# A change to a kernel

A Trainium2 kernel in raw Bass. Each change is traced through the code before it is run; then its result is given, and at the end why.

## The kernel

This version passes the check below. Parts that the changes do not touch are left out, as marked.

~~~python
import concourse.bass as bass
from concourse import mybir
from contextlib import ExitStack
def decoder_layer(nc: bass.Bass, d, out: bass.AP):
    fp32 = mybir.dt.float32
    fp32r = mybir.dt.float32r
    bf16 = mybir.dt.bfloat16
    u32 = mybir.dt.uint32
    ALU = mybir.AluOpType
    ACT = mybir.ActivationFunctionType
    AX = mybir.AxisListType
    ACROSS_MAX = bass.bass_isa.ReduceOp.max
    P = 128
    B, S, D = d["x"].shape
    TT = S // P
    CH = 512
    NC = S // CH
    TC = CH // P
    DA = D // P
    HALF = P // 2
    H1, HD1, NF = 16, 16, 64
    V1W = HD1 + 1
    PAIRS1 = H1 // 2
    WIN = 3 * 2 * V1W
    FIRST_SUMS = H1 // 2 + 2
    EPS_LN = 1e-5
    H2, HD2 = 8, 32
    DCP, SKV = d["ctxT"].shape[0], d["ctxT"].shape[2] // B
# ... lines 29 to 39 left out
    HK = H3 * HD3
    G = H3 * E3
    BLOCKS = [(c, j) for c in range(NC) for j in range(TC * (c + 1))]
    NB = len(BLOCKS)
    NEP = E3 * PAIRS3
    RING = 4
    LAG = 2
    SLOTS = 2
    MASKS = 4
    SUMMED = [(0, 0), (0, 1), (0, 2), (1, 0), (1, 1), (0, 3), (1, 2), (1, 3)]
    SUMMED += [(e, p) for e in range(2, E3) for p in range(PAIRS3)]
    LAST_OF = {e: max(n for n, (x, _) in enumerate(SUMMED) if x == e) for e in range(E3)}
    GW = G + H3
    ctx = ExitStack()
    with ctx:
        def sb(name, shape, dt=fp32):
            return ctx.enter_context(nc.sbuf_tensor(name, shape, dt))
        X = sb("X", [P, B, TT, D])
        WkT, WqT, WvT, WoT = (sb(n, [P, DA, D]) for n in ("WkT", "WqT", "WvT", "WoT"))
        W0 = sb("W0", [P, DA, H1 // DA * NF])
        W2q, W2o = sb("W2q", [P, DA, D]), sb("W2o", [P, DA, D])
        Wg = sb("Wg", [P, DA, 96])
# ... lines 62 to 64 left out
        wide_hi, wide_lo = (sb(n, [P, DA, S], fp32r) for n in ("wide_hi", "wide_lo"))
        cols = sb("cols", [P, 8])
        rows = sb("rows", [P, 3, D])
        const = sb("const", [P, 2 * P + 96 + G + E3])
# ... lines 69 to 74 left out
        neg = sb("neg", [P, 2, P], bf16)
        kblk = sb("kblk", [P, B, DA, 4 * SKV])
        vblk = sb("vblk", [P, B, K2C, WIDE2])
        xT = sb("xT", [P, DA, S])
# ... lines 79 to 84 left out
        shift = sb("shift", [P, 4, 1])
        top = sb("top", [P, 2, H1])
        rc = sb("rc", [P, 2, H1])
        N1_at = lambda k: min(max(0, k - 1), PAIRS1 - 3) * 2 * V1W
        REGION = 15968
        region = sb("region", [P, REGION])
        at = [0]
        def view(words):
            v = region[:, at[0]:at[0] + words]
            at[0] += words
            assert at[0] <= REGION, at
            return v
        W2k = view(2 * D)[0:DCP].rearrange("p (i n) -> p i n", i=2)
        W2v = view(2 * D)[0:DCP].rearrange("p (i n) -> p i n", i=2)
        ctxT = view(2 * B * SKV)[0:DCP].rearrange("p (i n) -> p i n", i=2)
        bv2 = view(D)
        neg_f = view(2 * P).rearrange("p (i s) -> p i s", i=2)
        at[0] = (TT - 1) * H1 * NF
        v2 = view(B * H2 * V2W)[0:SKV].rearrange("p (b h w) -> p b h w", b=B, h=H2)
        at[0] = 0
        E1 = view(TT * H1 * NF).rearrange("p (t n) -> p t n", t=TT)
        kqT = view(DA * S).rearrange("p (a s) -> p a s", a=DA)
        phi_all = view(2 * H1 * NF)
        phi = phi_all.rearrange("p (i n) -> p i n", i=2)
        kk = phi_all.rearrange("p (a s) -> p a s", a=DA)
        V1_all = view((TT - 1) * H1 * V1W + (PAIRS1 - 1) * 2 * V1W + WIN)
        V1 = V1_all[:, 0:TT * H1 * V1W].rearrange("p (t h w) -> p t h w", t=TT, h=H1)
        mk_all = view(TT * H1)
        mk = mk_all.rearrange("p (t h) -> p t h", t=TT)
        ak_all = view(TT * H1)
        ak = ak_all.rearrange("p (t h) -> p t h", t=TT)
        ak_top = view(H1)
        k_max = view(H1)
        N1w = view(PAIRS1 * WIN).rearrange("p (k w) -> p k w", k=PAIRS1)
        at[0] = 0
        N1T = view(CH)
        at[0] = 5 * 1024
        cx = view(2 * D).rearrange("p (i n) -> p i n", i=2)
        cxT = view(2 * DA * P).rearrange("p (i a s) -> p i a s", i=2, a=DA)
        phT = view(2 * H1 * NF).rearrange("p (i n) -> p i n", i=2)
        at[0] = 0
        V3 = view(TT * PAIRS3 * 3 * HD3).rearrange("p (t a k) -> p t a k", t=TT, a=PAIRS3)
        V3_heads = V3.rearrange("p t a (i k) -> p t a i k", i=3)[:, :, :, 0:3:2, :]
        V3_ones = V3[:, :, :, HD3:2 * HD3]
        oT = view(PAIRS3 * S).rearrange("p (a s) -> p a s", a=PAIRS3)
        shared = at[0]
        PT = view(RING * CH).rearrange("p (n s) -> p n s", n=RING)
        after = at[0]
        at[0] = shared
        g3, gw, one = (view(TT * G).rearrange("p (t h e) -> p t h e", t=TT, h=H3) for _ in range(3))
        gidx = view(TT * H3).rearrange("p (t h) -> p t h", t=TT)
        at[0] = after
        raw = view(2 * S).rearrange("p (i s) -> p i s", i=2)
        masks = raw.rearrange("p i s -> p (i s)").bitcast(bf16).rearrange("p (n s) -> p n s", n=MASKS)
# ... lines 139 to 149 left out
        hot_rows = nc.dram_tensor("hot_rows", (B, G, S), bf16, kind="Internal").ap()
        gate_rows = nc.dram_tensor("gate_rows", (B, H3, S), fp32, kind="Internal").ap()
        halves_kept = nc.dram_tensor("halves_kept", (2 * E3, 2, P, 4 * D), fp32, kind="Internal").ap()
        ps = ctx.enter_context(nc.psum_tensor("ps", [P, 8, CH], fp32))
        PER = dict(
# ... lines 155 to 170 left out
        sem = {n: ctx.enter_context(nc.semaphore(n)) for n in PER}
        (const_in, cols_in, rows_in, kv_in, side_in, wk_in, shift_made, x_next, front_in, later_in, w3_in, expert_in,
         v2_placed, stored, cleared, blocks_clear, casts, w3_hi, w3_lo, c2k_ps, c2v_ps, c2k_sb, c2v_sb, dve_step) = (
            ctx.enter_context(nc.semaphore(n)) for n in (
                "const_in", "cols_in", "rows_in", "kv_in", "side_in", "wk_in", "shift_made", "x_next", "front_in", "later_in",
                "w3_in", "expert_in", "v2_placed", "stored", "cleared", "blocks_clear", "casts", "w3_hi", "w3_lo",
                "c2k_ps", "c2v_ps", "c2k_sb", "c2v_sb", "dve_step"))
        rows_kept, gates_in = (ctx.enter_context(nc.semaphore(n)) for n in ("rows_kept", "gates_in"))
        x_in = [ctx.enter_context(nc.semaphore(f"x_in{i}")) for i in range(TT // 2)]
        mask_in = [ctx.enter_context(nc.semaphore(f"mask_in{i}")) for i in range(MASKS)]
        piece_kept, piece_in = ([ctx.enter_context(nc.semaphore(f"{n}{i}")) for i in range(SLOTS)]
                                for n in ("piece_kept", "piece_in"))
        block = ctx.enter_context(nc.Block())
        def until(eng, name, b, k):
            if b * PER[name] + k > 0:
                eng.wait_ge(sem[name], b * PER[name] + k)
        SETUP = 7
        LOADS_KV, LOADS_SIDE, LOADS_FRONT, LOADS_LATER = 3, 2, 3, 4
        N1_RUNS = [(0, 1, 0), (1, PAIRS1 - 1, 2 * V1W), (PAIRS1 - 1, PAIRS1, 4 * V1W)]
        PIECES = 2 * E3
        V2_RUNS = [(h, max(h * SKV, c * P), min((h + 1) * SKV, (c + 1) * P), c)
                   for c in range(K2C) for h in range(FIRST2[c], FIRST2[c] + HEADS2[c])]
        SPLIT_AT = (3, 8)
        ROUND_AT = {(5, 4): 0, (5, 6): 1, (5, 8): 2, (5, 10): 3, (6, 6): 4, (7, 6): 5}
        PARTS = [(p, c * CH, (c + 1) * CH) for p in range(PAIRS3) for c in range(NC)]
        PARTS[-1:] = [(PAIRS3 - 1, CH, CH + CH // 2), (PAIRS3 - 1, CH + CH // 2, S)]
        NORMALISED_AFTER = (0, 1, 4)
        STATS_AT = {3 * t + 6: t for t in range(TT)}
        APPLY_AT = {3 * t + 8: t for t in range(TT)}
        TURN_AT = {3 * t + 9: t for t in range(TT)}
        SQUARES_AT = {1: range(0, 2), 2: range(2, 6), 5: range(6, 10), 6: range(10, 14), 7: range(14, 16)}
        QUERIES_AT = {3: (0,), 4: (1,), 7: (2, 3)}
        OFFSET = (0, 10)
        VALUES_AT = OFFSET[1] + TT + 1
        LAST = VALUES_AT + TT
        GATES_AT, GATE_BANK = (VALUES_AT + 2, VALUES_AT + 5), (6, 5)
        SCORES = [(t, c) for t in range(TT) for c in range(t // TC + 1)]
        SCORES_AT = {3: (0, 1, 2), 4: (3, 4), 5: (5, 6), 6: (7, 8), 7: (9, 10), 8: (11,)}
        MAX_ROW_AT = 9
        PROJECT_AT = (3, 5, 7, 10)
        BY_SCALAR = 5
        SUM_BANK = (3, 7)
        MAX_BANKS = 3
        max_bank = lambda h, m: ((4, 5, 7) if h == 0 else (0, 1, 2))[m % MAX_BANKS]
        PROJECT_FIRST, SCORES_FIRST = 4 * TT, 5 * TT + 4
        ENDS = [sum(TC * (k + 1) for k in range(c + 1)) for c in range(NC)]
        def row_bank(b, a, t):
            return 7 if a else 3 if b else 2 + t % 2
        def due(s, lag):
            return [(a, s - OFFSET[a] - lag) for a in range(2) if 0 <= s - OFFSET[a] - lag < TT]
        def piece_used(eng, b, q):
            if q < E3:
                until(eng, "val_ps", b, (q + 1) * TT)
            else:
                until(eng, "mo_used", b, LAST_OF[q - E3] + 1)
        def piece_here(eng, b, q):
            if b == 0 and q < E3:
                until(eng, "piece_lo", 0, q + 1)
            else:
                eng.wait_ge(piece_in[q % SLOTS], 32 * ((b * PIECES + q - E3) // SLOTS + 1))
        @block.sync
        def _(sp):
# ... lines 233 to 238 left out
            for w, n in ((W2k, "W2k"), (W2v, "W2v"), (ctxT, "ctxT")):
                sp.dma_start(w, d[n]).then_inc(kv_in, 16)
            sp.dma_start(WkT[:, :, :], d["WkT"]).then_inc(wk_in, 16)
            sp.dma_start(cols[:, :], d["cols"]).then_inc(cols_in, 16)
            for w, n in ((bv2, "bv2"), (neg_f, "neg_f")):
                sp.dma_start(w, d[n]).then_inc(side_in, 16)
            sp.dma_start(rows[:, :, :], d["rows"]).then_inc(rows_in, 16)
            for w, n in ((W0, "W0"), (WvT, "WvT"), (WqT, "WqT")):
                sp.dma_start(w[:, :, :], d[n]).then_inc(front_in, 16)
            for w, n in ((WoT, "WoT"), (W2q, "W2q"), (W2o, "W2o"), (Wg, "Wg")):
                sp.dma_start(w[:, :, :], d[n]).then_inc(later_in, 16)
# ... lines 250 to 253 left out
            for h, r0, r1, c in V2_RUNS:
                w0 = (h - FIRST2[c]) * V2W
                sp.dma_start(vblk[r0 - c * P:r1 - c * P, :, c, w0:w0 + V2W],
                             v2[r0 - h * SKV:r1 - h * SKV, :, h, :]).then_inc(v2_placed, 16)
            sp.wait_ge(w3_lo, 1)
            sp.dma_start(expert[:, :], d["W3k"]).then_inc(w3_in, 16)
            sp.wait_ge(w3_lo, 2)
            def keep_rows(b):
                until(sp, "gT_a", b, 1)
                sp.dma_start(hot_rows[b], hot_T).then_inc(rows_kept, 16)
                sp.dma_start(gate_rows[b], gate_T).then_inc(rows_kept, 16)
            def fetch_piece(b, q):
                for half, w in enumerate((expert_hi, expert_lo)):
                    sp.dma_start(w[:, q % SLOTS, :].bitcast(fp32), halves_kept[q, half]
                                 ).then_inc(piece_in[q % SLOTS], 16)
            def fetch_mask(b, n):
                e, p = SUMMED[n]
                for i in range(2):
                    row = (2 * p + i) * E3 + e
                    sp.dma_start(masks[i * HALF:(i + 1) * HALF, n % MASKS, :],
                                 hot_rows[b, row:row + 1, :].broadcast_to([HALF, S])
                                 ).then_inc(mask_in[n % MASKS], 16)
# ... lines 276 to 326 left out
            def clear(what, value):
                pool.memset(what, value).then_inc(cleared, 1)
                cleared_so_far[0] += 1
                pool.wait_ge(cleared, cleared_so_far[0])
            clear(minus_half[:, :], -0.5)
            def piece_low(b, q):
                g = b * PIECES + q
                until(pool, "piece_hi", b, q + 1)
                pool.tensor_tensor(expert_lo[:, g % SLOTS, :], expert[:, :],
                                   expert_hi[:, g % SLOTS, :].bitcast(fp32), ALU.subtract
                                   ).then_inc(sem["piece_lo"], 1)
                until(pool, "piece_lo", b, q + 1)
            def queries_low(b, h):
                i, own = h % 2, HALF * (h % 2)
                until(pool, "qq_ready", b, 2 * h + 1)
                if h >= 2:
                    until(pool, "st_ps", b, (h - 1) * NB)
                pool.tensor_tensor(qx[i][own:own + HALF, :], raw[own:own + HALF, 0, :],
                                   qq[i][own:own + HALF, :].bitcast(fp32), ALU.subtract
                                   ).then_inc(sem["qx_ready"], 1)
                until(pool, "qx_ready", b, h + 1)
# ... lines 348 to 362 left out
                def add_bias(b, a, t):
                    until(pool, "xn_ready", b, a * TT + t + 1)
                    if b + a + t == 0:
                        pool.wait_ge(rows_in, 16)
                    pool.tensor_tensor(X[:, b, t, :], X[:, b, t, :], rows[:, 1 + a, :],
                                       ALU.add).then_inc(sem["bias_added"], 1)
                    until(pool, "bias_added", b, a * TT + t + 1)
                def norm_step(b, a, s):
                    if s < TT:
                        rstd_of(b, a, s)
                    if s and a < 2:
                        add_bias(b, a, s - 1)
# ... lines 375 to 432 left out
                def outputs_low(k):
                    p, c0, c1 = PARTS[k]
                    until(pool, "o_round", b, k + 1)
                    pool.tensor_tensor(o_lo(p)[:, c0:c1], oT[:, p, c0:c1], o_lo(p)[:, c0:c1].bitcast(fp32),
                                       ALU.subtract).then_inc(sem["o_lo_ready"], 1)
                    until(pool, "o_lo_ready", b, k + 1)
# ... lines 439 to 455 left out
        def _(act):
            def copy(dst, src, name):
                act.activation(dst, src, ACT.Copy).then_inc(sem[name], 1)
            def norm_apply(b, a, t):
                i, idx = t % 4, a * TT + t
                until(act, "shift_ready", b, idx + 1)
                if idx >= 2:
                    until(act, "xnT_ps", b, idx - 1)
                act.activation(xn[:, t % 2, :], X[:, b, t, :], ACT.Identity, bias=shift[:, i, 0:1],
                               scale=rstd[:, i, 0:1]).then_inc(sem["xn_ready"], 1)
            def norm_evac(b, a, t):
                until(act, "xnT_ps", b, a * TT + t + 1)
                if a == 2:
                    act.activation(wide_hi[:, :, t * P:(t + 1) * P],
                                   ps[:, 7, 0:D].rearrange("p (a s) -> p a s", a=DA), ACT.Copy)
                copy(xT[:, :, t * P:(t + 1) * P],
                     ps[:, row_bank(b, a, t), 0:D].rearrange("p (a s) -> p a s", a=DA), "xT_ready")
            def biased(dst, n, bank, col, ready, name, b):
                c, half = n // 2, n % 2
                until(act, ready, b, n + 1)
                act.activation(dst[:, half, c * CH:(c + 1) * CH], ps[:, bank + n % 2, :], ACT.Identity,
                               bias=cols[:, col + half:col + half + 1]).then_inc(sem[name], 1)
            def piece_high(b, q):
                g = b * PIECES + q
                act.wait_ge(expert_in, 16 * (g + 1))
                if SLOTS <= q < E3 + SLOTS:
                    piece_used(act, b, q - SLOTS)
                if q >= SLOTS:
                    act.wait_ge(piece_kept[q % SLOTS], 32 * (q // SLOTS))
                copy(expert_hi[:, g % SLOTS, :], expert[:, :], "piece_hi")
            for t in range(TT):
                if t < BY_SCALAR:
                    norm_apply(0, 0, t)
                if t:
                    norm_evac(0, 0, t - 1)
            norm_evac(0, 0, TT - 1)
            def cross_blocks(bb):
                for a in range(DA):
                    for h in range(4):
                        r, col = HD2 * h, (a * B + bb) * SKV
                        last = act.activation(kblk[r:r + HD2, bb, a, h * SKV:(h + 1) * SKV],
                                              ps[r:r + HD2, 7, col:col + SKV], ACT.Identity,
                                              bias=cols[r:r + HD2, 6 + a:7 + a])
                last.then_inc(c2k_sb, 1)
            act.wait_ge(cols_in, 16)
            act.wait_ge(blocks_clear, 2)
            act.wait_ge(c2k_ps, DA)
            for b in range(B):
                for n in range(2 * NC):
                    biased(kqT, n, 2, 2, "k_ps", "k_sb", b)
                until(act, "k_sb", b, 2 * NC)
                act.activation(kk, kqT, ACT.Square).then_inc(sem["kk_sb"], 1)
                for t in range(TT):
                    queries = QUERIES_AT.get(t, ())
                    for n in queries[:1]:
                        biased(kqT, n, 7 - n % 2, 0, "q_ps", "q_sb", b)
                    if t == TT - 1:
                        until(act, "ak_ready", b, 1)
                        act.activation(ak_all, ak_all, ACT.Exp).then_inc(sem["w_ready"], 1)
                    until(act, "fk_sub", b, t + 1)
                    act.activation(E1[:, t, :], E1[:, t, :], ACT.Exp).then_inc(sem["e_ready"], 1)
                    for n in queries[1:]:
                        biased(kqT, n, 7 - n % 2, 0, "q_ps", "q_sb", b)
                    if b == 0 and t < B:
                        cross_blocks(t)
                    if b == 0 and t in (0, 4):
                        i = t // 4
                        act.wait_ge(w3_in, 16 * (i + 1))
                        act.activation(W3_hi[:, i].rearrange("p a n -> p (a n)"), expert[:, :], ACT.Copy
                                       ).then_inc(w3_hi, 1)
                def gates(c):
                    until(act, "gate_ps", b, c + 1)
                    act.activation(g3[:, c * TC:(c + 1) * TC].rearrange("p t h e -> p (t h e)"),
                                   ps[:, GATE_BANK[c], 0:TC * G], ACT.Exp, scale=-1.0).then_inc(sem["gate_exp"], 1)
                def features_exp(a, t):
                    wide, scale = (H1 * NF, 1.0) if a == 0 else (K2, SCALE2)
                    until(act, "f_sub", b, a * TT + t + 1)
                    act.activation(phi[:, t % 2, 0:wide], phi[:, t % 2, 0:wide], ACT.Exp,
                                   scale=scale).then_inc(sem["f_exp"], 1)
                for s in range(LAST):
# ... lines 536 to 541 left out
                    for a, t in due(s, 1):
# ... lines 543 to 546 left out
                        if a == 0:
                            copy(phT[:, i, :], ps[:, 0:2, :].rearrange("p a s -> p (a s)"), "fT_sb")
                        else:
                            act.activation(phT[:, i, 0:CH], ps[:, 0, :], ACT.Copy)
                            copy(phT[0:K2L, i, CH:CH + P], ps[0:K2L, 1, 0:P], "fT_sb")
                    for a, t in due(s, 0):
                        if s != 1:
# ... lines 554 to 574 left out
                def qk_evac(p, n):
                    i, c = n // NC, n % NC
                    until(act, "qk_ps", b, p * 2 * NC + n + 1)
                    if p and n == 0:
                        until(act, "kst_ready", b, 4 * p)
                        until(act, "qx_ready", b, 2 * p)
                        until(act, "kx_ready", b, 2 * p)
                        until(act, "qq_ready", b, 4 * p)
                    act.activation(raw[:, i, c * CH:(c + 1) * CH], ps[:, 6, :], ACT.Copy,
                                   scale=(SCALE3, 1.0)[i]).then_inc(sem["qk_sb"], 1)
                def split(h, k):
                    i, own, oth = h % 2, HALF * (h % 2), HALF * (1 - h % 2)
                    if k == 0:
                        until(act, "qk_sb", b, (h // 2 + 1) * 2 * NC)
                        if h >= 2:
                            until(act, "st_ps", b, (h - 1) * NB)
                        copy(qq[i][own:own + HALF, :], raw[own:own + HALF, 0, :], "qq_ready")
                    elif k == 1:
                        copy(qq[i][oth:oth + HALF, :], raw[own:own + HALF, 0, :], "qq_ready")
                    else:
                        copy(kx[i][own:own + HALF, :], raw[own:own + HALF, 1, :], "kx_ready")
                def rounded(k):
                    p, c0, c1 = PARTS[k]
                    until(act, "oT_ready", b, k + 1)
                    copy(o_lo(p)[:, c0:c1], oT[:, p, c0:c1], "o_round")
                def spread_gates(p):
                    act.wait_ge(rows_kept, 32 * (b + 1))
                    until(act, "oT_ready", b, NC * p)
                    for i in range(2):
                        act.dma_start(gb[i * HALF:(i + 1) * HALF, :],
                                      gate_rows[b, 2 * p + i:2 * p + i + 1, :].broadcast_to([HALF, S])
                                      ).then_inc(gates_in, 16)
                def evacuate(h, c):
                    own, oth, cs = HALF * (h % 2), HALF * (1 - h % 2), slice(c * CH, (c + 1) * CH)
                    until(act, "av_used", b, h * NB + ENDS[c])
                    if h % 2 == 0 and h:
                        until(act, "oT_ready", b, (h // 2 - 1) * NC + c + 1)
                    copy(rden[own:own + HALF, cs], ps[oth:oth + HALF, SUM_BANK[c], :], "o_sb")
                    copy(oT[own:own + HALF, h // 2, cs], ps[own:own + HALF, SUM_BANK[c], :], "o_sb")
# ... lines 614 to 653 left out
        def _(dve):
            steps = [0]
            def step(ins):
                steps[0] += 1
                ins.then_inc(dve_step, 1)
                dve.wait_ge(dve_step, steps[0])
            def norm_stats(b, a, t):
                i, idx = t % 4, a * TT + t
                step(dve.bn_stats(st[:, t % 2, :], X[:, b, t, :]))
                if idx >= 4:
                    until(dve, "shift_ready", b, idx - 3)
                dve.bn_aggr(mv[:, i, :], st[:, t % 2, :]).then_inc(sem["var_ready"], 1)
            dve.memset(kblk[:, :, :, :], 0.0).then_inc(blocks_clear, 1)
            dve.memset(vblk[:, :, :, :], 0.0).then_inc(blocks_clear, 1)
            for t in range(TT):
# ... lines 669 to 671 left out
            for t in range(BY_SCALAR, TT):
                until(dve, "shift_ready", 0, t + 1)
                until(dve, "xn_ready", 0, t)
                until(dve, "xnT_ps", 0, t - 1)
                dve.tensor_scalar(xn[:, t % 2, :], X[:, 0, t, :], mv[:, t % 4, 0:1], rstd[:, t % 4, 0:1],
                                  ALU.subtract, ALU.mult).then_inc(sem["xn_ready"], 1)
            dve.wait_ge(const_in, 16)
            dve.wait_ge(side_in, 16 * LOADS_SIDE)
            dve.tensor_copy(ident_b[:, :], ident).then_inc(casts, 1)
            dve.tensor_copy(neg[:, :, :], neg_f).then_inc(casts, 1)
            step(dve.memset(v2[:, :, :, HD2:V2W], 1.0))
            for bb in range(B):
                dve.wait_ge(c2v_ps, bb + 1)
                dve.tensor_tensor(v2[:, bb, :, 0:HD2],
                                  ps[0:SKV, 6, bb * D:(bb + 1) * D].rearrange("p (h k) -> p h k", h=H2),
                                  bv2[0:SKV].rearrange("p (h k) -> p h k", h=H2),
                                  ALU.add).then_inc(c2v_sb, 1)
            for b in range(B):
                dve.memset(V1[:, :, :, HD1:V1W], 1.0).then_inc(sem["v_ones"], 1)
                dve.memset(V1_all[:, TT * H1 * V1W:], 1.0).then_inc(sem["v_ones"], 1)
                def key_weights():
                    until(dve, "kk_ps", b, 1)
                    step(dve.scalar_tensor_tensor(ak_all, ps[:, 6, 0:TT * H1], -0.5, mk_all, ALU.mult, ALU.add))
                    dve.tensor_reduce(ak_top, ak.rearrange("p t h -> p h t"), AX.X, ALU.max
                                      ).then_inc(sem["ak_top_ready"], 1)
                for t in range(TT):
                    f = ps[:, 2 - 2 * (t % 2):4 - 2 * (t % 2), :].rearrange("p g (a h f) -> p a g h f", a=DA, f=NF)
                    m4 = mk[:, t, :].rearrange("p (a g h) -> p a g h", a=DA, g=2)
                    e4 = E1[:, t, :].rearrange("p (a g h f) -> p a g h f", a=DA, g=2, f=NF)
                    until(dve, "fk_ps", b, t + 1)
                    for a in range(DA):
                        dve.tensor_reduce(m4[:, a], f[:, a], AX.X, ALU.max).then_inc(sem["mk_ready"], 1)
# ... lines 704 to 708 left out
                    for a in range(DA):
                        until(dve, "mk_ready", b, t * DA + a + 1)
                        last = dve.tensor_tensor(e4[:, a], f[:, a],
                                                 m4[:, a].unsqueeze(3).broadcast_to([P, 2, H1 // 4, NF]),
                                                 ALU.subtract)
                    last.then_inc(sem["fk_sub"], 1)
                    if t == TT - 1:
                        until(dve, "k_max_ready", b, 1)
                        dve.tensor_tensor(ak, ak, k_max.unsqueeze(1).broadcast_to([P, TT, H1]),
                                          ALU.subtract).then_inc(sem["ak_ready"], 1)
                    until(dve, "v_ps", b, t + 1)
                    dve.tensor_tensor(V1[:, t, :, 0:HD1],
                                      ps[:, 4 + t % 2, 0:D].rearrange("p (h k) -> p h k", h=H1),
                                      rows[:, 0, :].rearrange("p (h k) -> p h k", h=H1),
                                      ALU.add).then_inc(sem["v_sb"], 1)
                def gates(c):
                    ts = slice(c * TC, (c + 1) * TC)
                    g3f = g3[:, ts].rearrange("p t h e -> p (t h e)")
                    g3c, gwc, onec, hotc, gt, gi = (v[:, ts] for v in (g3, gw, one, hot, gtop, gidx))
# ... lines 728 to 746 left out
                def place_sums():
                    until(dve, "nT_ps", b, 1)
                    until(dve, "windows_clear", b, 1)
                    nT = ps[:, 5, :].rearrange("p (k w) -> p k w", w=HALF)
                    for k0, k1, w0 in N1_RUNS:
                        dve.tensor_copy(N1w[0:HALF, k0:k1, w0:w0 + V1W], nT[0:HALF, k0:k1, 0:V1W]
                                        ).then_inc(sem["n_blk"], 1)
                        dve.tensor_copy(N1w[HALF:P, k0:k1, w0 + V1W:w0 + 2 * V1W], nT[HALF:P, k0:k1, V1W:2 * V1W]
                                        ).then_inc(sem["n_blk"], 1)
                for s in range(LAST):
                    if s - 2 in GATES_AT:
                        gates(GATES_AT.index(s - 2))
                    for a, t in due(s, 0):
                        i = t % 2
                        H = (H1, H2)[a]
                        until(dve, "f_ps", b, a * TT + t + 1)
                        F = (NF, SKV)[a]
# ... lines 764 to 784 left out
                    for a, t in due(s, 2):
                        i = t % 2
                        H, HD, W = (H1, HD1, V1W) if a == 0 else (H2, HD2, V2W)
# ... lines 788 to 806 left out
                def split(h):
                    i, own, oth = h % 2, HALF * (h % 2), HALF * (1 - h % 2)
                    until(dve, "qk_sb", b, (h // 2 + 1) * 2 * NC)
                    if h >= 2:
                        until(dve, "st_ps", b, (h - 1) * NB)
                    dve.tensor_copy(kst[i][own:own + HALF, :], raw[own:own + HALF, 1, :]
                                    ).then_inc(sem["kst_ready"], 1)
                    until(dve, "kst_ready", b, 2 * h + 1)
                    dve.tensor_tensor(kst[i][oth:oth + HALF, :], raw[own:own + HALF, 1, :],
                                      kst[i][own:own + HALF, :].bitcast(fp32), ALU.subtract
                                      ).then_inc(sem["kst_ready"], 1)
                def maximum(h, m):
                    i, (t, c) = h % 2, SCORES[m]
                    if h >= 2 and m == 0:
                        until(dve, "mxT_ps", b, h - 1)
                    w, at_mx = min(CH, (t + 1) * P - c * CH), t if t < TC else t + TC * (c + 1)
                    until(dve, "s_ps", b, h * NB + m + 1)
                    dve.tensor_reduce(mx[:, i, at_mx:at_mx + 1], ps[:, max_bank(h, m), 0:w], AX.X, ALU.max
                                      ).then_inc(sem["s_max"], 1)
                    if m == NB - 1:
                        until(dve, "s_max", b, (h + 1) * NB)
                        dve.tensor_reduce(mx[:, i, TC:TT], mx[:, i, TT:2 * TT].rearrange("p (c t) -> p t c", c=NC),
                                          AX.X, ALU.max).then_inc(sem["tile_max"], 1)
                def max_row(h):
                    i, oth = h % 2, HALF * (1 - h % 2)
                    until(dve, "mxT_ps", b, h + 1)
                    if b == 0 and h < 2:
                        dve.wait_ge(cleared, SETUP)
                    dve.scalar_tensor_tensor(qx[i][oth:oth + TT, :].rearrange("p (t s) -> p t s", t=TT),
                                             ps[0:TT, 6, 0:P].unsqueeze(1).broadcast_to([TT, TT, P]), -1.0,
                                             ident[0:TT, 0:TT].unsqueeze(2).broadcast_to([TT, TT, P]),
                                             ALU.mult, ALU.mult).then_inc(sem["m_row"], 1)
                def inverted(k, c0, c1):
                    until(dve, "o_sb", b, 2 * (NC * (2 * PARTS[k][0] + 1) + c0 // CH) + 1)
                    step(dve.reciprocal(rden[:, c0:c1], rden[:, c0:c1]))
                def weighted(k):
                    p, c0, c1 = PARTS[k]
                    cs = slice(c0, c1)
                    if c0 == 0:
                        dve.wait_ge(gates_in, 32 * (b * PAIRS3 + p + 1))
                    step(dve.tensor_tensor(rden[:, cs], rden[:, cs], gb[:, cs], ALU.mult))
                    until(dve, "o_sb", b, 2 * (NC * (2 * p + 1) + c0 // CH + 1))
                    dve.tensor_tensor(oT[:, p, cs], oT[:, p, cs], rden[:, cs], ALU.mult
                                      ).then_inc(sem["oT_ready"], 1)
                def normalise(k):
                    inverted(k, *PARTS[k][1:])
                    weighted(k)
# ... lines 854 to 880 left out
                def masked(n):
                    p, i = SUMMED[n][1], n % 2
                    dve.wait_ge(mask_in[n % MASKS], 32 * ((b * NEP + n) // MASKS + 1))
                    if n < 2:
                        until(dve, "st_ps", b, (H3 - 1 + n) * NB)
                    else:
                        until(dve, "mo_used", b, n - 1)
                    dve.tensor_tensor(kst[i][:, :], oT[:, p, :], masks[:, n % MASKS, :], ALU.mult
                                      ).then_inc(sem["mo_hi_ready"], 1)
                    until(dve, "o_lo_ready", b, min(NC * (p + 1), len(PARTS) - 1) + p // (PAIRS3 - 1))
                    dve.tensor_tensor(qq[i][:, :], o_lo(p).bitcast(fp32), masks[:, n % MASKS, :], ALU.mult
                                      ).then_inc(sem["mo_lo_ready"], 1)
# ... lines 893 to 909 left out
        def _(pe):
            mm = pe.matmul
            def norm_transpose(b, a, t):
                idx = a * TT + t
                until(pe, "xn_ready", b, idx + 1)
                until(pe, "xT_ready", b, idx if b + a else idx - 1)
                for h in range(DA):
                    last = pe.transpose(ps[:, row_bank(b, a, t), h * P:(h + 1) * P],
                                        xn[:, t % 2, h * P:(h + 1) * P], ident)
                last.then_inc(sem["xnT_ps"], 1)
            def values(b, n):
# ... lines 921 to 928 left out
                elif n >= 4 + TT:
                    until(pe, "val_v", b, n - 3 - TT)
                rows_of, columns = slice(t * P, (t + 1) * P), lambda w, i: w[:, g % SLOTS, i * HK:(i + 1) * HK]
                parts = [(x, w, i) for i in range(DA)
                         for x, w in ((wide_hi, expert_hi), (wide_hi, expert_lo), (wide_lo, expert_hi))]
                for k, (x, w, i) in enumerate(parts):
                    last = mm(ps[:, n % 4, :], x[:, i, rows_of], columns(w, i),
                              start=(k == 0), stop=(k == len(parts) - 1))
                last.then_inc(sem["val_ps"], 1)
            def projection(n, bank, w, name):
                c, half = n // 2, n % 2
                for i in range(DA):
                    last = mm(ps[:, bank + n % 2, :], w[:, i, half * P:(half + 1) * P],
                              xT[:, i, c * CH:(c + 1) * CH], start=(i == 0), stop=(i == DA - 1))
                last.then_inc(sem[name], 1)
            def cross_keys(a):
                for i in range(2):
                    last = mm(ps[:, 7, a * B * SKV:(a + 1) * B * SKV], W2k[:, i, a * P:(a + 1) * P], ctxT[:, i, :],
                              start=(i == 0), stop=(i == 1))
                last.then_inc(c2k_ps, 1)
            def cross_values(bb):
                for i in range(2):
                    last = mm(ps[0:SKV, 6, bb * D:(bb + 1) * D], ctxT[:, i, bb * SKV:(bb + 1) * SKV], W2v[:, i, :],
                              start=(i == 0), stop=(i == 1))
                last.then_inc(c2v_ps, 1)
            pe.wait_ge(const_in, 16)
            for t in range(TT):
                norm_transpose(0, 0, t)
                if t == 2:
                    pe.wait_ge(kv_in, 16 * LOADS_KV)
                if 2 <= t < 2 + B:
                    cross_values(t - 2)
                if 2 + B <= t < 2 + B + DA:
                    cross_keys(t - 2 - B)
            pe.wait_ge(wk_in, 16)
            for b in range(B):
                until(pe, "xT_ready", b, TT)
                for n in range(2 * NC):
                    if n >= 2:
                        until(pe, "k_sb", b, n - 1)
                    projection(n, 2, WkT, "k_ps")
                until(pe, "k_sb", b, 2 * NC)
                if b == 0:
                    pe.wait_ge(c2v_sb, B)
                    pe.wait_ge(front_in, 16 * LOADS_FRONT)
                if b:
                    until(pe, "out_ready", b - 1, TC)
                for t in range(TT):
                    if t >= 2:
                        until(pe, "fk_sub", b, t - 1)
                    for a in range(DA):
                        for g in range(2):
                            r, wide = slice(g * HALF, (g + 1) * HALF), CH // 2
                            last = mm(ps[:, 2 - 2 * (t % 2) + g, a * wide:(a + 1) * wide],
                                      kqT[r, a, t * P:(t + 1) * P], W0[r, a, g * wide:(g + 1) * wide],
                                      start=True, stop=True)
                    last.then_inc(sem["fk_ps"], 1)
                    if t >= 2:
                        until(pe, "v_sb", b, t - 1)
                    for i in range(DA):
                        last = mm(ps[:, 4 + t % 2, 0:D], xT[:, i, t * P:(t + 1) * P], WvT[:, i, :],
                                  start=(i == 0), stop=(i == DA - 1))
                    last.then_inc(sem["v_ps"], 1)
                    if t == min(SQUARES_AT):
                        until(pe, "kk_sb", b, 1)
                    for m in SQUARES_AT.get(t, ()):
                        last = mm(ps[:, 6, m * 8:m * 8 + 96], kk[:, m % DA, m // DA * P:(m // DA + 1) * P],
                                  head_of, start=(m == 0), stop=(m == TT * DA - 1), skip_group_check=True)
                    if t == max(SQUARES_AT):
                        last.then_inc(sem["kk_ps"], 1)
                    for n in QUERIES_AT.get(t, ()):
                        if b + n == 0:
                            pe.wait_ge(c2k_sb, B)
                        until(pe, "q_sb", b, n)
                        projection(n, 7 - n % 2, WqT, "q_ps")
                until(pe, "fk_sub", b, TT - 1)
                if b == 0:
                    pe.wait_ge(later_in, 16 * LOADS_LATER)
                def gates(c):
                    until(pe, "xT_ready", b, 2 * TT + (c + 1) * TC)
                    until(pe, "cx_ready", b, 2 * TT)
                    if c:
                        until(pe, "var_ready", b, 3 * TT)
                    for t in range(TC):
                        for i in range(DA):
                            last = mm(ps[:, GATE_BANK[c], t * G:t * G + 96],
                                      xT[:, i, (c * TC + t) * P:(c * TC + t + 1) * P], Wg[:, i, :],
                                      start=(t + i == 0), stop=(t == TC - 1 and i == DA - 1), skip_group_check=True)
                    last.then_inc(sem["gate_ps"], 1)
                for s in range(LAST):
                    for a, t in due(s, 0):
                        if a == 0:
                            until(pe, "q_sb", b, 2 * (t // TC + 1))
                        else:
                            until(pe, "q2_sb", b, 2 * (t // TC + 1) if s <= TT + 5 else 2 * NC)
                            if t == 0:
                                pe.wait_ge(v2_placed, 16 * len(V2_RUNS))
                        until(pe, "f_sub", b, a * TT + t)
                        wide = (P * DA, 2 * SKV)[a]
                        for i in range(DA):
                            for g in range(2):
                                r, cols_of = slice(g * HALF, (g + 1) * HALF), slice(g * wide, (g + 1) * wide)
                                last = mm(ps[:, 2 + g, i * wide:(i + 1) * wide], kqT[r, i, t * P:(t + 1) * P],
                                          W0[r, i, cols_of] if a == 0 else kblk[r, b, i, cols_of],
                                          start=True, stop=True)
                        last.then_inc(sem["f_ps"], 1)
                    if s == 2:
# ... lines 1036 to 1111 left out
                def project(p, n):
                    which, c = n // NC, n % NC
                    until(pe, "qk_sb", b, p * 2 * NC + n)
                    if n in (0, 2 * NC - 1) and p:
                        until(pe, "m_row", b, 2 * p - 1 + (n > 0))
                    parts = [(w, x, i) for i in range(DA)
                             for w, x in ((W3_hi, wide_hi), (W3_lo, wide_hi), (W3_hi, wide_lo))]
                    for k, (w, x, i) in enumerate(parts):
                        last = mm(ps[:, 6, :], w[:, which, i, p * P:(p + 1) * P], x[:, i, c * CH:(c + 1) * CH],
                                  start=(k == 0), stop=(k == len(parts) - 1))
                    last.then_inc(sem["qk_ps"], 1)
# ... lines 1123 to 1138 left out
                def max_rows(h):
                    until(pe, "tile_max", b, h + 1)
                    until(pe, "qk_sb", b, min((h + 1) // 2 + 1, PAIRS3) * 2 * NC - (h % 2 and h + 1 < H3))
                    pe.transpose(ps[0:TT, 6, 0:P], mx[:, h % 2, 0:TT], ident).then_inc(sem["mxT_ps"], 1)
# ... lines 1143 to 1222 left out
def kernel(x, ctx_768, L0_attn_Wq, L0_attn_bq, L0_attn_Wk, L0_attn_bk, L0_attn_Wv, L0_attn_bv, L0_attn_Wo,
# ... lines 1224 to 1229 left out
    P = 128
    arr = lambda a: np.asarray(a)
    def halves(w):
        w = arr(w)
        return w.reshape(w.shape[0] // P, P, -1).transpose(1, 0, 2)
    x, c = arr(x), arr(ctx_768)
    B, S, D = x.shape
    DC = c.shape[2]
    f = x.dtype
    wrf = arr(L0_attn_Wrf)[0]
    H1, HD1, NF = wrf.shape
# ... lines 1241 to 1244 left out
    E, H, _, K = ve.shape
# ... lines 1246 to 1250 left out
    TT = S // P
    const = np.concatenate([
        np.eye(P), np.where(r // NF == k // NF, 1e-6, 0.0),
        (r // HD1 == np.arange(96)[None, :]), (r % (H * E) == np.arange(H * E)[None, :]),
        np.tile(np.arange(E)[None, :], (P, 1))], axis=1).astype(f)
# ... lines 1256 to 1276 left out
    for name, a in data.items():
        a = np.ascontiguousarray(a)
        arrays[f"in_{name}"] = a
        d[name] = nc.dram_tensor(f"in_{name}", a.shape, mybir.dt.from_np(a.dtype), kind="ExternalInput").ap()
    out = nc.dram_tensor("out_0", (B, S, D), mybir.dt.from_np(x.dtype), kind="ExternalOutput").ap()
# ... lines 1282 to 1285 left out
~~~

## The check

Each version is built for the chip and then run in the instruction-level simulator with its race detector on. The run must end, and the outputs must be finite and agree with the reference within bounds. A version can fail by a data race, a semaphore race, a deadlock, NaN or inf, wrong values, a read of memory that it has not written, or a refusal by the build. The simulator fills memory that was never written with NaN and refuses most reads of bytes that still belong to an earlier tile.

## Change 1, to the kernel above

~~~diff
--- before.py
+++ after.py
@@ -94,6 +94,7 @@
             at[0] += words
             assert at[0] <= REGION, at
             return v
+        at[0] = TC * H1 * NF
         W2k = view(2 * D)[0:DCP].rearrange("p (i n) -> p i n", i=2)
         W2v = view(2 * D)[0:DCP].rearrange("p (i n) -> p i n", i=2)
         ctxT = view(2 * B * SKV)[0:DCP].rearrange("p (i n) -> p i n", i=2)
@@ -215,7 +216,7 @@
         PROJECT_FIRST, SCORES_FIRST = 4 * TT, 5 * TT + 4
         ENDS = [sum(TC * (k + 1) for k in range(c + 1)) for c in range(NC)]
         def row_bank(b, a, t):
-            return 7 if a else 3 if b else 2 + t % 2
+            return 7 if a else 3 if b else 4 + t % 2
         def due(s, lag):
             return [(a, s - OFFSET[a] - lag) for a in range(2) if 0 <= s - OFFSET[a] - lag < TT]
         def piece_used(eng, b, q):
@@ -488,21 +489,24 @@
                     norm_apply(0, 0, t)
                 if t:
                     norm_evac(0, 0, t - 1)
+                if t == TC:
+                    act.wait_ge(cols_in, 16)
+                    for n in range(2):
+                        biased(kqT, n, 0, 2, "k_ps", "k_sb", 0)
             norm_evac(0, 0, TT - 1)
-            def cross_blocks(bb):
-                for a in range(DA):
-                    for h in range(4):
-                        r, col = HD2 * h, (a * B + bb) * SKV
-                        last = act.activation(kblk[r:r + HD2, bb, a, h * SKV:(h + 1) * SKV],
-                                              ps[r:r + HD2, 7, col:col + SKV], ACT.Identity,
-                                              bias=cols[r:r + HD2, 6 + a:7 + a])
-                last.then_inc(c2k_sb, 1)
-            act.wait_ge(cols_in, 16)
             act.wait_ge(blocks_clear, 2)
             act.wait_ge(c2k_ps, DA)
+            for a in range(DA):
+                for h in range(4):
+                    r = HD2 * h
+                    last = act.activation(kblk[r:r + HD2, :, a, h * SKV:(h + 1) * SKV],
+                                          ps[r:r + HD2, 7, a * B * SKV:(a + 1) * B * SKV]
+                                          .rearrange("p (b s) -> p b s", b=B), ACT.Identity,
+                                          bias=cols[r:r + HD2, 6 + a:7 + a])
+            last.then_inc(c2k_sb, 1)
             for b in range(B):
-                for n in range(2 * NC):
-                    biased(kqT, n, 2, 2, "k_ps", "k_sb", b)
+                for n in range(0 if b else 2, 2 * NC):
+                    biased(kqT, n, 0, 2, "k_ps", "k_sb", b)
                 until(act, "k_sb", b, 2 * NC)
                 act.activation(kk, kqT, ACT.Square).then_inc(sem["kk_sb"], 1)
                 for t in range(TT):
@@ -516,8 +520,6 @@
                     act.activation(E1[:, t, :], E1[:, t, :], ACT.Exp).then_inc(sem["e_ready"], 1)
                     for n in queries[1:]:
                         biased(kqT, n, 7 - n % 2, 0, "q_ps", "q_sb", b)
-                    if b == 0 and t < B:
-                        cross_blocks(t)
                     if b == 0 and t in (0, 4):
                         i = t // 4
                         act.wait_ge(w3_in, 16 * (i + 1))
@@ -952,37 +954,49 @@
                               start=(i == 0), stop=(i == 1))
                 last.then_inc(c2v_ps, 1)
             pe.wait_ge(const_in, 16)
-            for t in range(TT):
+            def key_projection(b, n):
+                until(pe, "xT_ready", b, (n // 2 + 1) * TC)
+                if n >= 2:
+                    until(pe, "k_sb", b, n - 1)
+                projection(n, 0, WkT, "k_ps")
+            def key_features(b, t):
+                until(pe, "k_sb", b, 2 * NC if t else 2)
+                if t >= 2:
+                    until(pe, "fk_sub", b, t - 1)
+                for a in range(DA):
+                    for g in range(2):
+                        r, wide = slice(g * HALF, (g + 1) * HALF), CH // 2
+                        last = mm(ps[:, 2 - 2 * (t % 2) + g, a * wide:(a + 1) * wide],
+                                  kqT[r, a, t * P:(t + 1) * P], W0[r, a, g * wide:(g + 1) * wide],
+                                  start=True, stop=True)
+                last.then_inc(sem["fk_ps"], 1)
+            for t in range(TC):
                 norm_transpose(0, 0, t)
-                if t == 2:
-                    pe.wait_ge(kv_in, 16 * LOADS_KV)
-                if 2 <= t < 2 + B:
-                    cross_values(t - 2)
-                if 2 + B <= t < 2 + B + DA:
-                    cross_keys(t - 2 - B)
             pe.wait_ge(wk_in, 16)
+            for n in range(2):
+                key_projection(0, n)
+            for t in range(TC, TC + 2):
+                norm_transpose(0, 0, t)
+            pe.wait_ge(kv_in, 16 * LOADS_KV)
+            for bb in range(B):
+                cross_values(bb)
+            for a in range(DA):
+                cross_keys(a)
+            for t in range(TC + 2, TT):
+                norm_transpose(0, 0, t)
+            pe.wait_ge(front_in, 16 * LOADS_FRONT)
+            key_features(0, 0)
             for b in range(B):
-                until(pe, "xT_ready", b, TT)
-                for n in range(2 * NC):
-                    if n >= 2:
-                        until(pe, "k_sb", b, n - 1)
-                    projection(n, 2, WkT, "k_ps")
-                until(pe, "k_sb", b, 2 * NC)
+                for n in range(0 if b else 2, 2 * NC):
+                    key_projection(b, n)
                 if b == 0:
+                    until(pe, "xT_ready", 0, TT)
                     pe.wait_ge(c2v_sb, B)
-                    pe.wait_ge(front_in, 16 * LOADS_FRONT)
-                if b:
+                else:
                     until(pe, "out_ready", b - 1, TC)
                 for t in range(TT):
-                    if t >= 2:
-                        until(pe, "fk_sub", b, t - 1)
-                    for a in range(DA):
-                        for g in range(2):
-                            r, wide = slice(g * HALF, (g + 1) * HALF), CH // 2
-                            last = mm(ps[:, 2 - 2 * (t % 2) + g, a * wide:(a + 1) * wide],
-                                      kqT[r, a, t * P:(t + 1) * P], W0[r, a, g * wide:(g + 1) * wide],
-                                      start=True, stop=True)
-                    last.then_inc(sem["fk_ps"], 1)
+                    if b + t:
+                        key_features(b, t)
                     if t >= 2:
                         until(pe, "v_sb", b, t - 1)
                     for i in range(DA):
@@ -998,7 +1012,7 @@
                         last.then_inc(sem["kk_ps"], 1)
                     for n in QUERIES_AT.get(t, ()):
                         if b + n == 0:
-                            pe.wait_ge(c2k_sb, B)
+                            pe.wait_ge(c2k_sb, 1)
                         until(pe, "q_sb", b, n)
                         projection(n, 7 - n % 2, WqT, "q_ps")
                 until(pe, "fk_sub", b, TT - 1)
~~~

### Trace

1. Hunks in order.
 - Region: `at[0] = TC * H1 * NF` moves `W2k`, `W2v`, `ctxT`, `bv2` and `neg_f` from word 0 to word 4096.
 - `row_bank`: the first norm of batch 0 moves from PSUM banks 2/3 to 4/5.
 - ACT prologue: key evacuations n=0,1 run after `norm_evac(0, 0, 3)`. The cross blocks become one pass with both batches per instruction and one `c2k_sb` increment. Key evacuations read banks 0/1, and the batch 0 loop starts at n=2.
 - ACT loop: `cross_blocks(t)` is removed.
 - PE: `key_projection` uses banks 0/1 and `key_features` is a function. The prologue is reordered, with `key_features(0, 0)` at its end, and the waits on `xT_ready`, `k_sb` and `front_in` are redistributed.
 - PE: the `c2k_sb` wait drops from B to 1.

2. Region space. `W2k` is 4096..4608, `W2v` is 4608..5120, and `ctxT` starts at 5120 with `2 * B * SKV` words. Then come 256 words of `bv2` and 256 of `neg_f`. `SKV` must be at most 128, because `v2` is sliced `[0:SKV]`, and B is not printed as a number. With B=2, even SKV=128 ends the set at 6144, below `v2` at 7*1024 = 7168. `kqT` starts at 8192. The early `kqT` writes therefore touch none of these views.

3. Does an early E1 write destroy a setup operand? `key_features(0, 0)` lets DVE write `E1[:, 0, :]`, words 0..1024, and the setup views start at tile 4. Before its loop DVE has issued `tensor_copy(neg...)` and the additions with `bv2`, and its own `mk_ready` wait ahead of each `E1` write covers them. `E1[:, 4, :]` is written after `fk_ps` reaches 5. That increment follows `cross_values` and `cross_keys` on PE, and the tensor engine page of the Trainium skill says that matmuls complete in program order. The reads of `W2k`, `W2v` and `ctxT` are over by then. `v2` still lies in tile 7 as before, and its placement guard is in lines the change does not touch.

4. ACT and PE prologue for circular waits.
 - PE transposes t=0..3. Transpose 3 needs `xn_ready` 4 and `xT_ready` 2.
 - ACT at t=4 runs `norm_apply(4)`, needing `xnT_ps` 3, then `norm_evac(3)`, giving `xT_ready` 4. It then waits `k_ps` 1 and 2.
 - PE `key_projection(0, 0)` waits `xT_ready` (0+1)*4 = 4, which is met before ACT blocks. Both projections run, `k_ps` = 2, and ACT gives `k_sb` = 2.
 - PE transpose 4 needs `xn_ready` 5 and `xT_ready` 3. Transpose 5 needs `xn_ready` 6 from DVE, which waits `xn_ready` 5 and `xnT_ps` 4. Transpose 7 needs `xT_ready` 6, and ACT evacuates 4 and 5 without any other wait.
 - `wk_in`, `cols_in` and `front_in` depend only on loads that SP issues early. No cycle forms.

5. Operands of n=0,1. c = 0, so columns 0..511 of `xT` are read, tiles 0..3, covered by `xT_ready` 4. The results fill `kqT[:, 0, 0:512]` and `kqT[:, 1, 0:512]`. `key_features(0, 0)` reads columns 0..127 of both halves after `until(pe, "k_sb", b, 2 * NC if t else 2)`, which is 2. `W0` is covered by `front_in`. Each byte has been written.

6. Banks in the prologue. Transposes use 4/5, keys 0/1, cross values 6, cross keys 7, features of tile 0 use 2/3. Transpose t reuses the bank of t-2, whose evacuation is `xT_ready` t-1, exactly the wait. The first value matmul writes bank 4 after `until(pe, "xT_ready", 0, TT)`, so transposes 6 and 7 have been copied. Bank 6 is next written at t=1 by squares, after `c2v_sb` B. No pair collides.

7. Keys n=2,3 in batch 0. They wait `xT_ready` 8 and `k_sb` 1, then 2, so banks 0 and 1 are drained. ACT reaches their evacuation after `blocks_clear` 2 and `c2k_ps` 2, both produced earlier. The tile 1 features write banks 0/1 after `k_sb` 4. The tile 2 features write 2/3 after `fk_sub` 1. The middle trip t=5 writes 0/1 after `fk_sub` 4, covering tile 3. The last, t=7, waits `fk_sub` 6, covering tile 5. All of these close.

8. Is the merged cross block the same data? `cross_keys(a)` writes columns `a*B*SKV` on, ordered as `ctxT`'s columns, batch outer. The old column was `(a * B + bb) * SKV`. The `(b s)` view gives the same element to `kblk[r, bb, a, h*SKV + s]`. Both sides have shape [32, B, SKV], start at partition 0, 32, 64 or 96, and have legal later dims. ScalarE may read PSUM at fp32, and the bias slice matches in partitions.

9. `c2k_sb` now ends at 1, and the printed waiter asks 1. PE waits for it before q projection n=0 into bank 7, so the cross-key reads are finished; the same wait precedes PE's later reads of `kblk`. ACT alone increments it, so no mixed increments appear.

10. Semaphore totals. `k_sb` and `k_ps` still rise 4 per batch (2+2 in batch 0), `fk_ps` 8 per batch because `if b + t:` skips only the hoisted one. `xT_ready` is unchanged. DVE meets `fk_ps` 1 early, which is harmless: it then writes `E1` tile 0 and waits `v_ps` 1.

11. Batch 1 front. n=0,1 wait only for four tiles of `xT`; they read columns 0..511. n=2 waits `xT_ready` 8, so bank 3, the transpose bank there, is drained before tile 0 features use 2/3. ACT writes `kqT` (8192..10240), which overlaps late uses of the region. Its wait is `k_ps`, whose matmuls follow batch 0's last expert matmuls on PE, and those follow the DVE products that read `oT`. That ordering is the same as before.

12. Do batch 1's keys in banks 0/1 meet batch 0's outputs? The projections stand before `until(pe, "out_ready", b - 1, TC)`. Previously banks 2/3 were written at this point; 0/1 were first written at tile 1, after the wait. The output banks and their evacuation lie in left-out lines, so this cannot be settled directly. Eight output tiles of 256 words would fit two per bank, in four banks. The wait fits banks 4 and 5, first needed by the values of tiles 0 and 1. A layout containing 0/1 is not excluded by any printed line. This place stays open, with no printed evidence of a conflict.

13. Weighing. No printed line yields a cycle, an unwritten read, an illegal operand or a wrong index. The riskiest new access visible in full is PE's read of `kqT` for tile 0 ahead of the remaining keys, closed by `k_sb` 2. The residual risk is a race on PSUM banks 0/1 at the batch boundary, which rests on unseen lines. The forecast is a pass.

Verdict before the run: it passes the check (chance of passing: 75 in 100).

### Result

The version failed with a data race.

~~~text
PsumBankConflict: PSUM bank conflict (core 0): DVE READ(ps) and the earlier PE WRITE(ps) both use PSUM bank 6, partitions 0-31, and nothing orders them: the earlier instruction is PE instruction #20 and engine DVE is only synchronized with PE instructions through #18.
Prior Instruction I-5108 :  PE Matmult out=[dt.float32@ps_set+3328:[[4096, 77], [1, 256]]] in=[dt.float32@region_set+4864:[[15968, 96], [1, 256]], dt.float32@region_set+5351:[[15968, 96], [1, 77]]] start_tensor_calc=False stop_tensor_calc=True tile_size=(128, 128) tile_position=(0, 0)  update:S[c2v_ps]++1
Current Instruction I-2825 : DVE TensorTensor wait:S[c2v_ps]>=1 out=[dt.float32@region_set+7168:[[15968, 77], [33, 8], [1, 32]]] in=[dt.float32@ps_set+3072:[[4096, 77], [1, 256]], dt.float32@region_set+5428:[[15968, 77], [1, 256]]] op=AluOpType.add  update:S[c2v_sb]++1
~~~

## Trying a fix

The prior PE matmul writes 256 words at `ps` offset 3328, which is `cross_values(1)`. The current DVE addition reads bank 6 from 3072 for `bb` 0 and waits only `c2v_ps>=1`. That count covers PE through #18, not #20. Disjoint columns do not help, because both share one bank and quadrant. Before the change, PE issued `cross_values(1)` after transpose 3, and the DVE `tensor_scalar` for t=7 had waited `xnT_ps` 6, which covers transpose 5 and so both products. The change puts `for bb in range(B):` with `cross_values(bb)` after transpose 5, so that accidental cover is gone. DVE must wait for all B increments before its first read. Waiting there keeps the new PE order. The cross keys need no such cure: ACT already waits `c2k_ps` for DA.

~~~diff
--- before.py
+++ after.py
@@ -684,5 +684,5 @@
             step(dve.memset(v2[:, :, :, HD2:V2W], 1.0))
             for bb in range(B):
-                dve.wait_ge(c2v_ps, bb + 1)
+                dve.wait_ge(c2v_ps, B)
                 dve.tensor_tensor(v2[:, bb, :, 0:HD2],
                                   ps[0:SKV, 6, bb * D:(bb + 1) * D].rearrange("p (h k) -> p h k", h=H2),
~~~

With `c2v_ps` at B, both bank 6 products are complete before either DVE addition, and PE's later bank 6 writes still follow `c2v_sb` B. No cycle forms: PE needs only DVE's normalised tiles before these products, and DVE issues those tiles earlier. No count changes. The remaining risk is batch 1's keys in banks 0/1 ahead of the `out_ready` wait, whose output lines are left out; values use banks 0 to 3, so outputs likely lie elsewhere. Chance of passing: 83 in 100.

The patched version passed the check.

The pass confirms the wait on B and raises no conflict on banks 0/1, where the forecast guessed at left-out lines; the patched version was not run on a chip. It cures the fault and keeps the whole change, giving up only the first addition's chance to start before `cross_values(1)` completes. "DVE must wait for all B increments" is too strong: PE could instead wait for `c2v_sb` 1 before its second call.

## Why change 1 failed

The rule is in the check's message and in the Trainium skill's PSUM page: two engines on one bank and quadrant at the same time collide even at disjoint columns, with error 1004 and mostly wrong data for a reader. What protected these lines before was a wait meant for the `xn` slots, met earlier in DVE's own order. A chip would be exposed to harm whenever the two accesses overlap; this is not run.

The trace in hindsight. Step 6 went wrong at "No pair collides." It asked who writes bank 6 after the cross values, and took the two calls and their DVE reader as ordered. It never quoted `dve.wait_ge(c2v_ps, bb + 1)`, which admits DVE after the first call, while `for bb in range(B):` on PE issues the second with no wait between.

Step 4 came close. It placed DVE's `xnT_ps` waits beside the new PE order, but only to look for cycles. Carried on to t = 7, the same wait is seen to need only transpose 5, which PE now issues before the cross values. The printed code was enough to show this. Step 13 repeated the miss of step 6 when it placed the residual risk in banks 0/1 alone and forecast a pass.

Step 12's open question about banks 0/1 concerns lines that the patched version also has, and the simulator raised nothing there. The addresses in the message give B = 2 and SKV = 77, inside the bound of step 2.

To carry over. When a change moves matmuls later in PE's order, recheck every reader of their PSUM bank for protection that came from an unrelated, earlier wait. Where several matmul groups share a bank and quadrant, a reader's wait must cover the last group that can be in flight, even if it reads only the first group's columns, unless the writer is held back until the read is done.
